# Routing rank arithmetic, order of the routing tables on the vector engine with a separate readiness semaphore, and start of the second weight loads

A Trainium2 kernel in raw Bass, reviewed for correctness before it was run.

## The reference

~~~python
import numpy as np
import jax
import jax.numpy as jnp
def _softmax(x, axis=-1):
    return jax.nn.softmax(x, axis=axis)
def _gelu(x):
    return jax.nn.gelu(x, approximate=True)
def _silu(x):
    return jax.nn.silu(x)
def _sigmoid(x):
    return jax.nn.sigmoid(x)
def _layernorm(x, axis=-1, eps=1e-05):
    m = jnp.mean(x, axis=axis, keepdims=True)
    v = jnp.var(x, axis=axis, keepdims=True)
    return (x - m) / jnp.sqrt(v + eps)
def _scatter_add(tgt, idx, src, axis=0):
    return tgt.at[idx].add(src)
def _segment_sum(src, seg, n):
    return jax.ops.segment_sum(src, seg, n)
kernel_name = 'mk_seq_postln_d1_jaxref_r4_8f288c'
def setup_inputs(seed: int=0):
    np.random.seed(seed)
    _w = jnp.asarray
    def _L0_attn_setup():
        import jax, jax.numpy as jnp
        import numpy as np
        B, T, D = (8, 1024, 256)
        def _ssm_scan(a_bc, bx):
            def combine(e1, e2):
                a1, u1 = e1
                a2, u2 = e2
                return (a1 * a2, a2 * u1 + u2)
            _, y = jax.lax.associative_scan(combine, (a_bc, bx), axis=1)
            return y
        key = jax.random.key(seed)
        k_x, k_a, k_b, k_w, k_bo = jax.random.split(key, 5)
        x = jax.random.normal(k_x, (B, T, D), dtype=jnp.float32)
        a = jax.random.normal(k_a, (D,), dtype=jnp.float32) * 0.5
        b = jax.random.normal(k_b, (D,), dtype=jnp.float32)
        w_out = jax.random.normal(k_w, (D, D), dtype=jnp.float32) * (1.0 / np.sqrt(D))
        b_out = jax.random.normal(k_bo, (D,), dtype=jnp.float32) * 0.01
        return {'x': x, 'a': a, 'b': b, 'w_out': w_out, 'b_out': b_out}
    _L0_attn_in = _L0_attn_setup()
    def _L0_ffn_setup():
        import jax, jax.numpy as jnp
        import numpy as np
        N_EXPERTS = 8
        TOP_K = 2
        key = jax.random.key(seed)
        k1, k2, k3, k4 = jax.random.split(key, 4)
        B, T, C, H, E = (2, 512, 256, 1024, N_EXPERTS)
        x = jax.random.normal(k1, (B, T, C), dtype=jnp.float32)
        router_w = jax.random.normal(k2, (E, C), dtype=jnp.float32) * 0.02
        w1 = jax.random.normal(k3, (E, C, H), dtype=jnp.float32) * (1.0 / np.sqrt(C))
        w2 = jax.random.normal(k4, (E, H, C), dtype=jnp.float32) * (1.0 / np.sqrt(H))
        return {'x': x, 'router_w': router_w, 'w1': w1, 'w2': w2}
    _L0_ffn_in = _L0_ffn_setup()
    _d = {'L0_attn_x': _L0_attn_in['x'], 'L0_attn_a': _L0_attn_in['a'], 'L0_attn_b': _L0_attn_in['b'], 'L0_attn_w_out': _L0_attn_in['w_out'], 'L0_attn_b_out': _L0_attn_in['b_out'], 'L0_ffn_router_w': _L0_ffn_in['router_w'], 'L0_ffn_w1': _L0_ffn_in['w1'], 'L0_ffn_w2': _L0_ffn_in['w2']}
    _x0 = _d['L0_attn_x']
    _d['L0_attn_x'] = jax.random.normal(jax.random.fold_in(jax.random.key(seed), 1), (8, 512, 256), dtype=_x0.dtype)
    del _x0
    return _d
def reference(L0_attn_x, L0_attn_a, L0_attn_b, L0_attn_w_out, L0_attn_b_out, L0_ffn_router_w, L0_ffn_w1, L0_ffn_w2):
    def _L0_attn_ref(x, a, b, w_out, b_out):
        import jax, jax.numpy as jnp
        import numpy as np
        B, T, D = (8, 1024, 256)
        def _ssm_scan(a_bc, bx):
            def combine(e1, e2):
                a1, u1 = e1
                a2, u2 = e2
                return (a1 * a2, a2 * u1 + u2)
            _, y = jax.lax.associative_scan(combine, (a_bc, bx), axis=1)
            return y
        ah = jnp.tanh(a)
        bx = b * x
        a_bc = jnp.broadcast_to(ah, x.shape)
        y = _ssm_scan(a_bc, bx)
        return jnp.einsum('btd,ed->bte', y, w_out) + b_out
    def _L0_ffn_ref(x, router_w, w1, w2):
        import jax, jax.numpy as jnp
        import numpy as np
        N_EXPERTS = 8
        TOP_K = 2
        B, T, C = x.shape
        E = N_EXPERTS
        xf = x.reshape(-1, C)
        logits = jnp.einsum('nc,ec->ne', xf, router_w)
        probs = jax.nn.softmax(logits, axis=-1)
        top_w, top_i = jax.lax.top_k(probs, TOP_K)
        top_w = top_w / jnp.sum(top_w, axis=-1, keepdims=True)
        comb = jnp.einsum('nk,nke->ne', top_w, jax.nn.one_hot(top_i, E, dtype=xf.dtype))
        h = jax.nn.gelu(jnp.einsum('nc,ech->enh', xf, w1), approximate=False)
        y = jnp.einsum('enh,ehc->enc', h, w2)
        out = jnp.einsum('ne,enc->nc', comb, y)
        return out.reshape(B, T, C)
    x = L0_attn_x
    x = _layernorm(x + _L0_attn_ref(x, L0_attn_a, L0_attn_b, L0_attn_w_out, L0_attn_b_out), axis=-1)
    x = _layernorm(x + _L0_ffn_ref(x, L0_ffn_router_w, L0_ffn_w1, L0_ffn_w2), axis=-1)
    return x
_drawn_inputs = setup_inputs
def setup_inputs(seed=0):
    import zlib
    import numpy as np
    out = dict(_drawn_inputs(seed))
    spreads = {}
    factors = {}
    for name, (base, spread) in spreads.items():
        noise = np.random.default_rng([zlib.crc32(name.encode()), seed]).standard_normal(out[name].shape)
        drawn = base * np.exp(spread * noise) if base else spread * noise
        out[name] = jnp.asarray(drawn.astype(out[name].dtype))
    for name, factor in factors.items():
        out[name] = (out[name] * factor).astype(out[name].dtype)
    return out
~~~

## The kernel before

This version passed the check below.

Parts that the change does not touch are left out, as marked.

~~~python
from contextlib import ExitStack
import concourse.bass as bass
from concourse import mybir
F32 = mybir.dt.float32
F16 = mybir.dt.float16
BF16 = mybir.dt.bfloat16
I32 = mybir.dt.int32
U32 = mybir.dt.uint32
ALU = mybir.AluOpType
ACT = mybir.ActivationFunctionType
AX = mybir.AxisListType
P = 128
EPS = 1e-5
XS = 2048.0
S_TOP = 16384.0
def later(c, ring=2):
    return not isinstance(c, int) or c >= ring
def skewed(eng, n, stages, first=0, last=0, there=None, unroll=2):
    looped = [s for s in stages if s[0] is not None]
    deepest = max(lag for lag, _ in looped)
    lo = max(deepest + 2, first)
    lo += -lo % unroll
# ... lines 23 to 41 left out
def build(nc, x, a, b, w_out, b_out, router_w, w1, w2, out, xh_rows, xs_rows, w_rows):
    B, S, D = x.shape
    E, _, H = w1.shape
    N = B * S
    NT = N // P
    DC = D // P
    HC = H // P
    K = 2
    CT = 2
    CH = CT * P
    NCH = N // CH
    RING = 4
    SUB = 2
    SL = SUB * P
    NJ = (K * N - E) // SL + E
    NQ = NJ * SUB
    LAST = 5
    FT = 4
    NF = NT // FT
    NH = NT // 2 * K
    WE = DC * H
# ... lines 63 to 69 left out
    with ExitStack() as ctx:
        def sb(name, shape, dt):
            return ctx.enter_context(nc.sbuf_tensor(name, shape, dt))
        def sem(name):
            return ctx.enter_context(nc.semaphore(name))
        def pair(name, n=2):
            return [sem(f"{name}{u}") for u in range(n)]
        bank = [ctx.enter_context(nc.psum_tensor(f"bank{i}", [P, 512], F32)) for i in range(8)]
        wbuf = [sb(f"wbuf{m}", [P, E + 1, WE], F32) for m in range(2)]
        spare = [w[:, 0, :] for w in wbuf]
        rows = [wbuf[1][:, E // 2 + 1 + i, :].rearrange("p (r k d) -> p r k d", r=RING, k=CT) for i in range(4)]
        wpart = [w[:, :, :].rearrange("p e n -> p (e n)").bitcast(F16) for w in wbuf]
        def w16(m, e, off, n):
            return wpart[m][:, bass.ds(e * (2 * WE) + off, n)]
        ident = sb("ident", [P, P], F32)
        ident16 = sb("ident16", [P, P], F16)
        before16 = sb("before16", [P, P], F16)
        ones16 = sb("ones16", [P, P], F16)
        rev = sb("rev", [P, NT, E], F32)
        keep = sb("keep", [P, E, NT], F32)
        tile_k = sb("tile_k", [P, E, NT // 2], F32)
        code = sb("code", [P, 2, NH], F16)
        iota_j = sb("iota_j", [P, NJ, E], F32)
        dump = sb("dump", [P, NQ], F32)
        one_e = sb("one_e", [P, E], F32)
        ab = sb("ab", [P, 2, DC], F32)
# ... lines 96 to 140 left out
        uny = sb("uny", [P, 1], F32)
        def rt(name, shape=(P, NT, E), dt=F32):
            return sb(name, list(shape), dt)
        ex, pr = rt("ex"), rt("pr")
        eq, oh1, oh2 = rt("eq"), rt("oh1"), rt("oh2")
        mx, sm, rs = rt("mx", (P, NT)), rt("sm", (P, NT)), rt("rs", (P, NT))
        p1, p2, k1 = rt("p1", (P, NT)), rt("p2", (P, NT)), rt("k1", (P, NT))
        wab = rt("wab", (P, K, NT))
        both = rt("both", (P, E, NT), F16)
        ptot, incl, slot = rt("ptot", (P, E, NT)), rt("incl", (P, E, NT)), rt("slot", (P, E, NT))
        cnt, nt, endt, base = rt("cnt", (P, E)), rt("nt", (P, E)), rt("endt", (P, E)), rt("base", (P, E))
        sl = rt("sl", (P, K, NT))
        sli, slr_i, slj_i = (rt(n, (P, K, NT), I32) for n in ("sli", "slr_i", "slj_i"))
        slr, slj = rt("slr", (P, NT * K), F16), rt("slj", (P, NT * K), F16)
        past = rt("past", (1, NJ, E))
        expf = rt("expf", (1, NJ))
        expert = rt("expert", (1, NJ + 1), I32)
        v0, vs, va, vneg, vk = (rt(n, (P, NQ)) for n in ("v0", "vs", "va", "vneg", "vk"))
        used = rt("used", (1, 1), I32)
        tok = rt("tok", (P, NQ))
        idx = rt("idx", (P, 3, NQ), U32)
        wabT = rt("wabT", (K * NT, P))
        taken[0] = 0
        row1h = parts([P, NH], F16)
        iota_r = part([P, NH], F16)
        col1h = parts([NQ, NH], F16)
        taken[0] = 0
        xg = parts([SUB, 2 * D], F16)
        xgT = parts([2 * DC, SL], F16)
        g = part([4, 512])
        hh = parts([HC, SL], F16)
        hl = parts([HC, SL], F16)
        ys = parts([SUB, D])
# ... lines 174 to 205 left out
        xh_stored = pair("xh_stored", RING)
        xs_stored = pair("xs_stored", RING)
        t2_done = sem("t2_done")
        xsT_done = sem("xsT_done")
# ... lines 210 to 218 left out
        dve_step = sem("dve_step")
        ex_in = sem("ex_in")
        ex_out = sem("ex_out")
        both_ready = sem("both_ready")
        rank_done = sem("rank_done")
        onehot_ready = sem("onehot_ready")
        onehot_used = sem("onehot_used")
        place_done = sem("place_done")
        route_ready = sem("route_ready")
        ix_ready = sem("ix_ready")
        iw_ready = sem("iw_ready")
        iy_ready = sem("iy_ready")
        wsl_loaded = pair("wsl_loaded")
        wabT_done = sem("wabT_done")
        wab_ready = sem("wab_ready")
        wabT_ready = sem("wabT_ready")
        w_stored = sem("w_stored")
        dump_ready = sem("dump_ready")
        xg_loaded = pair("xg_loaded")
# ... lines 238 to 263 left out
        def _(sp):
            def load_x(c, u, quarter):
                if later(c, RING):
                    sp.wait_ge(xT_done, c - 3)
                    apart(sp, xpb_done, c - 3)
                sp.dma_start(xin[u], x_c[bass.ds(c, 1)].rearrange("a p k d -> (a p) k d")
                             ).then_inc(x_loaded[u], 16)
            def load_matrix(m, e, loaded):
                place = wbuf[m][:, bass.ds(e + 1, 1), :].rearrange("p a (c n) -> p (a c) n", c=w_c[m].shape[2])
                sp.dma_start(place, w_c[m][bass.ds(e, 1)].rearrange("a p c n -> (a p) c n")
                             ).then_inc(loaded, 16)
            def load_w1(c, u, quarter):
                if u % 2 == 0:
                    e = quarter * 2 + u // 2
                    if later(e, 1):
                        apart(sp, w1_loaded, 16 * e)
                    load_matrix(0, e, w1_loaded)
            def load_w2(e):
                if e >= 2:
                    sp.wait_ge(w2_loaded[e % 2], 16 * (e // 2))
                load_matrix(1, e, w2_loaded[e % 2])
            skewed(sp, NCH, [(0, load_x), (4, load_w1)], unroll=RING)
            for e in range(E // 2):
                load_w2(e)
            sp.wait_ge(xT_done, NCH)
            sp.wait_ge(xpb_done, NCH)
            load_w2(4)
            sp.wait_ge(add_done, NCH)
            load_w2(5)
            sp.wait_ge(t2_done, NCH)
            sp.wait_ge(lo_done, NCH)
            for r in range(RING):
                sp.wait_ge(xs_stored[r], 16 * (NCH // RING))
            load_w2(6)
            for r in range(RING):
                sp.wait_ge(xh_stored[r], 16 * (NCH // RING))
            load_w2(7)
            sp.wait_ge(wabT_ready, 1)
            sp.dma_start(w_rows.rearrange("(n p) o -> n (p o)", p=P), wabT[:, :]).then_inc(w_stored, 16)
            def load_f(c, u, half):
                if later(c):
                    apart(sp, f_loaded[u], 16 * half)
                sp.dma_start(rf[:, bass.ds(c * FT, FT), :], xs_f[bass.ds(c, 1)].rearrange("a p k n -> (a p) k n")
                             ).then_inc(f_loaded[u], 16)
            def store_f(c, u, half):
# ... lines 309 to 311 left out
                sp.dma_start(out_f[bass.ds(c, 1)].rearrange("a p k d -> (a p) k d"),
                             of[:, bass.ds(c * FT, FT), :]).then_inc(f_stored[u], 16)
            sp.wait_ge(all_added, 1)
            skewed(sp, NF, [(0, load_f)])
            skewed(sp, NF, [(0, store_f)])
            for u in range(2):
                sp.wait_ge(f_stored[u], 16 * (NF // 2))
        @block.gpsimd
        def _(pool):
            made = [0]
            def fill(ins):
                made[0] += 1
                ins.then_inc(iota_made, 1)
                pool.wait_ge(iota_made, made[0])
            nc.gpsimd.memset(ones_ch, 1.0)
            nc.gpsimd.memset(eps1[:, :], EPS / XS ** 2)
            nc.gpsimd.memset(eps2[:, :], EPS * XS ** 2)
            fill(nc.gpsimd.memset(ident[:, :], 0.0))
            fill(nc.gpsimd.affine_select(out=ident[:, :], in_=ident[:, :], compare_op=ALU.not_equal, fill=1.0,
                                         base=0, pattern=[[-1, P]], channel_multiplier=1))
            nc.gpsimd.tensor_copy(ident16[:, :], ident[:, :]).then_inc(consts_made, 1)
            fill(nc.gpsimd.memset(ones16[:, :], 1.0))
            nc.gpsimd.affine_select(out=before16[:, :], in_=ones16[:, :], compare_op=ALU.is_gt, fill=0.0,
                                    base=0, pattern=[[1, P]], channel_multiplier=-1)
            loose = dict(allow_small_or_imprecise_dtypes=True)
            nc.gpsimd.iota(rev[:, :, :], pattern=[[0, NT], [-1, E]], base=E, channel_multiplier=0, **loose)
            nc.gpsimd.iota(tile_k[:, :, :], pattern=[[0, E], [SL, NT // 2]], base=0, channel_multiplier=0, **loose)
            nc.gpsimd.iota(iota_j[:, :, :], pattern=[[1, NJ], [0, E]], base=0, channel_multiplier=0, **loose)
            nc.gpsimd.iota(dump[:, :], pattern=[[0, NJ], [P, SUB]], base=N, channel_multiplier=1, **loose)
            nc.gpsimd.iota(code[:, 0, :], pattern=[[P, NT // 2], [0, K]], base=1, channel_multiplier=1, **loose)
            nc.gpsimd.iota(code[:, 1, :], pattern=[[-P, NT // 2], [0, K]], base=-1, channel_multiplier=-1, **loose)
            nc.gpsimd.memset(keep[:, :, 1:NT], 1.0)
            nc.gpsimd.memset(keep[:, :, 0:1], 0.0)
            nc.gpsimd.memset(one_e[:, :], 1.0).then_inc(consts_made, 1)
            def residual(c, u, quarter):
                pool.wait_ge(x_loaded[u], 16 * (quarter + 1))
                if later(c, RING):
                    pool.wait_ge(add_done, c - 3)
                nc.gpsimd.tensor_tensor(xpb[u], xin[u], bout, ALU.add).then_inc(xpb_done, 1)
            def low_part(c, u, quarter):
                pool.wait_ge(hi_done, c + 1)
                nc.gpsimd.tensor_tensor(xhl[u][:, :, D:2 * D], xs[u], xhl[u][:, :, 0:D], ALU.subtract
                                        ).then_inc(lo_done, 1)
            pool.wait_ge(small_loaded, 16 * 6)
            skewed(pool, NCH, [(0, residual), (4, low_part)], unroll=RING)
            loose = dict(allow_small_or_imprecise_dtypes=True)
            nc.gpsimd.iota(iota_r, pattern=[[1, P], [0, NH]], base=0, channel_multiplier=0, **loose
                           ).then_inc(consts_made, 1)
            pool.wait_ge(sqa_done, 1)
            nc.gpsimd.partition_all_reduce(sqa[:, :], sqm[:, :], P, bass.bass_isa.ReduceOp.max
                                           ).then_inc(sqa_done, 1)
            def column(idxs, kind, j, copied):
                nc.gpsimd.tensor_copy(idxs[:, :], idx[:, kind, bass.ds(j * SUB, SUB)]).then_inc(copied, 1)
                apart(pool, copied, j + 1)
            def gather(j, u, half):
# ... lines 367 to 376 left out
            def gather_w(j, u, half):
                if isinstance(j, int) and j == 0:
                    pool.wait_ge(w_stored, 16)
                if later(j):
                    apart(pool, wsl_loaded[u], 32 * half)
                column(iw[u], 1, j, iw_ready)
                if later(j):
                    apart(pool, ys_ready, SUB * (j - 1))
                for q in range(SUB):
                    nc.gpsimd.indirect_dma_start(
                        out=wsl[u][:, q:q + 1], out_offset=None, in_=w_rows,
                        in_offset=bass.IndirectOffsetOnAxis(ap=iw[u][:, q:q + 1], axis=0)
                        ).then_inc(wsl_loaded[u], 16)
            def scatter(j, u, half):
                if not isinstance(j, int) or j >= 1:
                    apart(pool, y_added, 32 * j)
                column(iy[u], 2, j, iy_ready)
                apart(pool, ys_ready, SUB * (j + 1))
                for q in range(SUB):
                    nc.gpsimd.indirect_dma_start(
                        out=xs_rows, out_offset=bass.IndirectOffsetOnAxis(ap=iy[u][:, q:q + 1], axis=0),
                        in_=ys[u][:, q, :], in_offset=None, compute_op=ALU.add).then_inc(y_added, 16)
            for r in range(RING):
                pool.wait_ge(xh_stored[r], 16 * (NCH // RING))
                pool.wait_ge(xs_stored[r], 16 * (NCH // RING))
            pool.wait_ge(route_ready, 1)
            pool.wait_ge(dump_ready, 16)
            tiles = tiles_used(pool)
            skewed(pool, NJ, [(0, gather), (3, scatter), (1, gather_w)], last=LAST, there=tiles)
            pool.wait_ge(y_added, tiles * 32)
            pool.sem_inc(all_added, 1)
        @block.tensor
        def _(pe):
            def transpose_x(c, u, quarter):
                pe.wait_ge(x_loaded[u], 16 * (quarter + 1))
                if later(c):
                    pe.wait_ge(bx_done, c - 1)
                for dc in range(DC):
                    for k in range(CT):
                        last = pe.transpose(bank[u % 2][:, dc * CH + k * P:dc * CH + (k + 1) * P],
                                            xin[u][:, k, dc * P:(dc + 1) * P], ident[:, :])
                last.then_inc(xT_done, 1)
# ... lines 419 to 428 left out
            def transpose_xs(c, u, quarter):
                pe.wait_ge(norm_done, c + 1)
                if later(c):
                    pe.wait_ge(xsT_done, c - 1)
# ... lines 433 to 437 left out
            def logits(c, r, quarter):
                u = r % 2
                pe.wait_ge(xsT_done, c + 1)
                for k in range(CT):
                    for dc in range(DC):
                        last = pe.matmul(bank[6][:, bass.ds((c * CT + k) * E, E)],
                                         xsT[u][:, dc * CH + k * P:dc * CH + (k + 1) * P],
                                         rwT[:, dc, :], start=(dc == 0), stop=(dc == DC - 1))
# ... lines 446 to 448 left out
            for dc in range(DC):
                for ec in range(DC):
                    pe.transpose(bank[7][:, dc * D + ec * P:dc * D + (ec + 1) * P],
                                 wo[:, ec, dc * P:(dc + 1) * P], ident[:, :])
                last = pe.transpose(bank[6][:, dc * E:(dc + 1) * E], rw[:, dc * P:(dc + 1) * P],
                                    ident[0:E, 0:E])
            last.then_inc(param_T, 1)
            pe.wait_ge(param_ready, 1)
            skewed(pe, NCH, [(0, transpose_x), (2, project), (4, transpose_xs), (5, logits)], unroll=RING)
            pe.wait_ge(both_ready, 1)
            pe.wait_ge(consts_made, 2)
            both_v = both[:, :, :].rearrange("p e t -> p (e t)")
            pe.matmul(bank[5][:, 0:E * NT], before16[:, :], both_v, start=True, stop=True)
            pe.matmul(bank[4][:, 0:E * NT], ones16[:, :], both_v, start=True, stop=True).then_inc(rank_done, 1)
            for h in range(2):
                pe.wait_ge(onehot_ready, h + 1)
                for n in range(NH):
                    last = pe.matmul(bank[n % K][:, 0:NQ], row1h[h][:, :, n], col1h[h][:, :, n],
                                     start=(h == 0 and n < K), stop=(h == 1 and n >= NH - K))
            last.then_inc(onehot_used, 1)
            pe.wait_ge(wab_ready, 1)
            pe.transpose(bank[2][0:K * NT, 0:P], wab[:, :, :].rearrange("p k t -> p (k t)"), ident[:, :]
                         ).then_inc(wabT_done, 1)
            def transpose_g(j, u, half):
                pe.wait_ge(xg_loaded[u], 32 * (half + 1))
                if later(j):
                    pe.wait_ge(xgT_ready, j - 1)
                t16 = bank[4 + u][:, :].bitcast(F16)
                for q in range(2 * DC):
                    for k in range(SUB):
# ... lines 479 to 498 left out
            def down(j, u, half):
                e = pe.value_load(expert[0:1, bass.ds(j, 1)], min_val=0, max_val=E - 1)
                if not isinstance(j, int) or j >= 1:
                    pe.wait_ge(ys_ready, SUB * j)
                for hc in range(HC):
                    if hc % 2 == 0:
                        pe.wait_ge(h_ready, 4 * j + hc // 2 + 1)
                    w_hi = w16(1, e, hc * D, D)
                    w_lo = w16(1, e, WE + hc * D, D)
                    for q in range(SUB):
                        c = slice(q * P, (q + 1) * P)
                        o = bank[6 + q][:, 0:D]
                        pe.matmul(o, hh[u][:, hc, c], w_hi, start=(hc == 0), stop=False)
                        pe.matmul(o, hh[u][:, hc, c], w_lo, start=False, stop=False)
                        last = pe.matmul(o, hl[u][:, hc, c], w_hi, start=False, stop=(hc == HC - 1))
                last.then_inc(down_done, 1)
            pe.wait_ge(route_ready, 1)
            skewed(pe, NJ, [(0, transpose_g), (1, up), (2, down)], last=LAST, there=tiles_used(pe))
        @block.scalar
        def _(act):
            def square(m, e, loaded, count):
                act.wait_ge(loaded, 16 * count)
                act.wait_ge(sq_done, m * E + e)
                act.activation(junk[:, :], wbuf[m][:, bass.ds(e + 1, 1), :].rearrange("p a n -> p (a n)"),
                               ACT.Square, accum_out=sq[:, m, bass.ds(e, 1)]).then_inc(sq_done, 1)
            def square_w1(c, u, quarter):
# ... lines 525 to 527 left out
            def scale_b(c, r, quarter):
# ... lines 529 to 532 left out
                for dc in range(DC):
                    last = act.activation(bx[u][:, dc, :], bank[u][:, dc * CH:(dc + 1) * CH], ACT.Copy,
                                          scale=ab[:, 1, dc:dc + 1])
                last.then_inc(bx_done, 1)
# ... lines 537 to 543 left out
            def high_part(c, u, quarter):
                act.wait_ge(norm_done, c + 1)
                if later(c, RING):
                    act.wait_ge(xh_stored[u], 16 * quarter)
                act.activation(xhl[u][:, :, 0:D], xs[u], ACT.Copy).then_inc(hi_done, 1)
            def store_x(c, u, quarter):
                act.wait_ge(norm_done, c + 1)
                act.dma_start(xs_c[bass.ds(c, 1)].rearrange("a p k n -> (a p) k n"), xs[u]
                              ).then_inc(xs_stored[u], 16)
# ... lines 553 to 556 left out
            def copy_xsT(c, r, quarter):
                u = r % 2
                act.wait_ge(t2_done, c + 1)
                if later(c):
                    act.wait_ge(logit_done, c - 1)
                act.activation(xsT[u], bank[4 + u][:, :], ACT.Copy).then_inc(xsT_done, 1)
            with nc.allow_non_contiguous_dma(reason="two vectors, one element a partition"):
                act.dma_start(ab[:, 0, :], a.rearrange("(c p) -> p c", p=P)).then_inc(small_loaded, 16)
# ... lines 565 to 593 left out
            def gelu(j, u, half):
                for q in range(4):
                    act.wait_ge(up_done, 4 * j + q + 1)
                    if not isinstance(j, int) or j >= 1:
                        act.wait_ge(h_ready, 4 * (j - 1) + q + 1)
                    act.activation(g[:, q, :], bank[q][:, :], ACT.Gelu, scale=unz[:, 0:1]
                                   ).then_inc(gelu_done, 1)
            def copy_y(j, u, half):
                act.wait_ge(down_done, j + 1)
                act.wait_ge(wsl_loaded[u], 32 * (half + 1))
                if later(j):
                    act.wait_ge(y_added, 32 * (j - 1))
                for q in range(SUB):
                    act.activation(ys[u][:, q, :], bank[6 + q][:, 0:D], ACT.Copy, scale=wsl[u][:, q:q + 1]
                                   ).then_inc(ys_ready, 1)
            split_high(1)
            act.wait_ge(route_ready, 1)
            skewed(act, NJ, [(0, gelu), (None, lambda s: split_high(s + 2)), (1, copy_y)], first=E - 2,
                   last=LAST, there=tiles_used(act))
            def f_deviation(c, u, half):
                act.wait_ge(f_mv, c + 1)
                if later(c):
                    act.wait_ge(f_rstd, c - 1)
                act.activation(fstd[u][:, :], fmv[u][:, :, 1], ACT.Sqrt, bias=eps2[:, 0:1]).then_inc(f_std, 1)
            def f_apply(c, u, half):
                apart(act, f_shift, c + 1)
# ... lines 620 to 626 left out
        def _(dve):
            def scan(c, r, quarter):
# ... lines 629 to 638 left out
                last.then_inc(scan_done, 1)
            def add(c, r, quarter):
                u = r % 2
                dve.wait_ge(proj_done, c + 1)
                dve.wait_ge(xpb_done, c + 1)
                dve.tensor_tensor(res[u][:, :, :].rearrange("p k d -> p (k d)"), bank[2 + u][:, :],
                                  xpb[r][:, :, :].rearrange("p k d -> p (k d)"), ALU.add).then_inc(add_done, 1)
            def statistics(c, r, quarter):
                u = r % 2
# ... lines 648 to 655 left out
            def normalise(c, r, quarter):
# ... lines 657 to 664 left out
                for k in range(CT):
                    last = dve.tensor_scalar(xs[r][:, k, :], res[u][:, k, :], mv[u][:, k, 0:1],
                                             rstd[u][:, k:k + 1], ALU.subtract, ALU.mult)
                last.then_inc(norm_done, 1)
            dve.wait_ge(th_ready, 1)
            dve.wait_ge(consts_made, 1)
# ... lines 671 to 684 left out
            def te(v):
                return v[:, :, :].rearrange("p e t -> p t e")
            dve.wait_ge(logit_done, NCH)
            dve.wait_ge(consts_made, 2)
            lg = bank[6][:, 0:NT * E].rearrange("p (t e) -> p t e", e=E)
            link(dve.tensor_reduce(mx[:, :], lg, AX.X, ALU.max))
            dve.tensor_tensor(ex[:, :, :], lg, over_e(mx), ALU.subtract).then_inc(ex_in, 1)
            dve.wait_ge(ex_out, 1)
            link(dve.tensor_reduce(sm[:, :], ex[:, :, :], AX.X, ALU.add))
            link(dve.reciprocal(rs[:, :], sm[:, :]))
            link(dve.tensor_tensor(pr[:, :, :], ex[:, :, :], over_e(rs), ALU.mult))
            link(dve.tensor_reduce(p1[:, :], pr[:, :, :], AX.X, ALU.max))
            link(dve.tensor_tensor(eq[:, :, :], pr[:, :, :], over_e(p1), ALU.is_equal))
            link(dve.tensor_tensor(eq[:, :, :], eq[:, :, :], rev[:, :, :], ALU.mult))
            link(dve.tensor_reduce(k1[:, :], eq[:, :, :], AX.X, ALU.max))
            link(dve.tensor_tensor(oh1[:, :, :], rev[:, :, :], over_e(k1), ALU.is_equal))
            link(dve.scalar_tensor_tensor(out=pr[:, :, :], in0=oh1[:, :, :], scalar=-4.0, in1=pr[:, :, :],
                                          op0=ALU.mult, op1=ALU.add))
            link(dve.tensor_reduce(p2[:, :], pr[:, :, :], AX.X, ALU.max))
            link(dve.tensor_tensor(eq[:, :, :], pr[:, :, :], over_e(p2), ALU.is_equal))
            link(dve.tensor_tensor(eq[:, :, :], eq[:, :, :], rev[:, :, :], ALU.mult))
            link(dve.tensor_reduce(k1[:, :], eq[:, :, :], AX.X, ALU.max))
            link(dve.tensor_tensor(oh2[:, :, :], rev[:, :, :], over_e(k1), ALU.is_equal))
            dve.tensor_tensor(te(both), oh1[:, :, :], oh2[:, :, :], ALU.add).then_inc(both_ready, 1)
            dve.wait_ge(rank_done, 1)
            link(dve.tensor_copy(ptot[:, :, :].rearrange("p e t -> p (e t)"), bank[4][:, 0:E * NT]))
            link(dve.tensor_tensor_scan(out=incl[:, :, :].rearrange("p e t -> p (e t)"),
                                        data0=keep[:, :, :].rearrange("p e t -> p (e t)"),
                                        data1=ptot[:, :, :].rearrange("p e t -> p (e t)"),
                                        initial=0.0, op0=ALU.mult, op1=ALU.add))
            link(dve.tensor_copy(cnt[:, :], incl[:, :, NT - 1]))
            few = slot[:, :, 0:NT // 2]
            link(dve.tensor_tensor(few, tile_k[:, :, :], cnt[:, :].unsqueeze(2).to_broadcast([P, E, NT // 2]),
                                   ALU.is_lt))
            link(dve.tensor_reduce(nt[:, :], few, AX.X, ALU.add))
            link(dve.tensor_scalar(nt[:, :], nt[:, :], 1.0, None, ALU.max))
            link(dve.tensor_tensor_scan(out=endt[:, :], data0=one_e[:, :], data1=nt[:, :], initial=0.0,
                                        op0=ALU.mult, op1=ALU.add))
            link(dve.tensor_tensor(base[:, :], endt[:, :], nt[:, :], ALU.subtract))
            link(dve.tensor_scalar(base[:, :], base[:, :], float(SL), None, ALU.mult))
            link(dve.tensor_tensor(incl[:, :, :], incl[:, :, :], ptot[:, :, :], ALU.subtract))
            link(dve.tensor_tensor(incl[:, :, :], incl[:, :, :], over_t(base), ALU.add))
            link(dve.tensor_tensor(slot[:, :, :].rearrange("p e t -> p (e t)"), bank[5][:, 0:E * NT],
                                   incl[:, :, :].rearrange("p e t -> p (e t)"), ALU.add))
            dve.tensor_tensor(eq[:, :, :], oh1[:, :, :], te(slot), ALU.mult)
            link(dve.tensor_tensor(ex[:, :, :], oh2[:, :, :], te(slot), ALU.mult))
            dve.tensor_reduce(sl[:, 0, :], eq[:, :, :], AX.X, ALU.add)
            link(dve.tensor_reduce(sl[:, 1, :], ex[:, :, :], AX.X, ALU.add))
            link(dve.tensor_copy(sli[:, :, :], sl[:, :, :]))
            dve.tensor_scalar(slr_i[:, :, :], sli[:, :, :], P - 1, None, ALU.bitwise_and)
            link(dve.tensor_scalar(slj_i[:, :, :], sli[:, :, :], 7, None, ALU.logical_shift_right))
            tk = "p (t k) -> p k t"
            dve.tensor_copy(slr[:, :].rearrange(tk, k=K), slr_i[:, :, :])
            link(dve.tensor_copy(slj[:, :].rearrange(tk, k=K), slj_i[:, :, :]))
            dve.wait_ge(consts_made, 3)
            for h in range(2):
                def over(v, n):
                    return v.unsqueeze(1).to_broadcast([P, n, NH])
                link(dve.tensor_tensor(col1h[h], iota_r[:, 0:NQ, :], over(slj[:, h * NH:(h + 1) * NH], NQ),
                                       ALU.is_equal))
# ... lines 745 to 747 left out
                if h == 0:
                    dve.wait_ge(sq_done, 2 * E)
                    dve.tensor_reduce(sqm[:, :], sq[:, :, :], AX.X, ALU.max).then_inc(sqa_done, 1)
            dve.wait_ge(top_done, 1)
            link(dve.tensor_scalar(top[:, :], top[:, :], 2.0 ** -40, None, ALU.max))
            link(dve.tensor_scalar(pow2[:, :].bitcast(I32), top[:, :].bitcast(I32), 0x7F800000, None,
                                   ALU.bitwise_and))
            link(dve.reciprocal(ipow2[:, :], pow2[:, :]))
            link(dve.tensor_scalar(ws[:, :], ipow2[:, :], S_TOP, None, ALU.mult))
            dve.tensor_scalar(unz[:, :], pow2[:, 0:1], 1.0 / (S_TOP * XS), None, ALU.mult)
            link(dve.tensor_scalar(hs[:, :], ipow2[:, 0:1], S_TOP / 256, None, ALU.mult))
            dve.scalar_tensor_tensor(out=uny[:, :], in0=pow2[:, 0:1], scalar=256 * XS / S_TOP ** 2,
                                     in1=pow2[:, 1:2], op0=ALU.mult, op1=ALU.mult).then_inc(scales_ready, 1)
            link(dve.tensor_tensor(sm[:, :], p1[:, :], p2[:, :], ALU.add))
            link(dve.reciprocal(rs[:, :], sm[:, :]))
            link(dve.tensor_scalar(rs[:, :], rs[:, :], uny[:, 0:1], None, ALU.mult))
            dve.tensor_tensor(wab[:, 0, :], p1[:, :], rs[:, :], ALU.mult)
            dve.tensor_tensor(wab[:, 1, :], p2[:, :], rs[:, :], ALU.mult).then_inc(wab_ready, 1)
            link(dve.tensor_tensor(past[:, :, :], iota_j[0:1, :, :],
                                   endt[0:1, :].unsqueeze(1).to_broadcast([1, NJ, E]), ALU.is_ge))
            link(dve.tensor_reduce(expf[:, :], past[:, :, :], AX.X, ALU.add))
            dve.tensor_scalar(used[:, :], endt[0:1, E - 1:E], float(NJ - LAST), None, ALU.max)
            dve.tensor_scalar(expert[:, 0:NJ], expf[:, :], float(E - 1), None, ALU.min)
            dve.wait_ge(wabT_done, 1)
            dve.tensor_copy(wabT[:, :], bank[2][0:K * NT, 0:P]).then_inc(wabT_ready, 1)
            def split_low(e):
                for m in range(2):
                    dve.wait_ge(whi_done, 2 * e + m + 1)
                    dve.scalar_tensor_tensor(out=w16(m, e, WE, WE), in0=wbuf[m][:, e + 1, :],
                                             scalar=ws[:, m:m + 1], in1=w16(m, e, 0, WE),
                                             op0=ALU.mult, op1=ALU.subtract).then_inc(w_ready, 1)
            dve.wait_ge(onehot_used, 1)
            link(dve.tensor_copy(v0[:, :], bank[0][:, 0:NQ]))
            dve.tensor_scalar(vk[:, :], bank[1][:, 0:NQ], 0.0, float(N), ALU.not_equal, ALU.mult)
            link(dve.tensor_tensor(vs[:, :], bank[1][:, 0:NQ], v0[:, :], ALU.add))
            dve.tensor_scalar(vneg[:, :], vs[:, :], 0.0, float(N // 2), ALU.is_lt, ALU.mult)
            dve.scalar_tensor_tensor(out=v0[:, :], in0=vs[:, :], scalar=0.0, in1=dump[:, :],
                                     op0=ALU.is_equal, op1=ALU.mult)
            link(dve.scalar_tensor_tensor(out=va[:, :], in0=vs[:, :], scalar=-1.0, in1=vs[:, :],
                                          op0=ALU.mult, op1=ALU.max))
            link(dve.tensor_tensor(va[:, :], va[:, :], vneg[:, :], ALU.add))
            link(dve.tensor_scalar(tok[:, :], va[:, :], -1.0, 0.0, ALU.add, ALU.max))
            dve.tensor_copy(idx[:, 0, :], tok[:, :])
            dve.tensor_tensor(idx[:, 1, :], tok[:, :], vk[:, :], ALU.add)
            dve.tensor_tensor(idx[:, 2, :], tok[:, :], v0[:, :], ALU.add).then_inc(route_ready, 1)
            split_low(0)
            def columns(j, u, half):
                dve.wait_ge(xgT_done, j + 1)
                if later(j):
                    dve.wait_ge(up_done, 4 * (j - 1))
                dve.tensor_copy(xgT[u].rearrange("p q s -> p (q s)"), bank[4 + u][:, :].bitcast(F16)
                                ).then_inc(xgT_ready, 1)
            def split(j, u, half):
                if later(j):
                    dve.wait_ge(down_done, j - 1)
                for q in range(4):
                    hi = hh[u][:, 2 * q:2 * q + 2, :].rearrange("p c s -> p (c s)")
                    lo = hl[u][:, 2 * q:2 * q + 2, :].rearrange("p c s -> p (c s)")
                    dve.wait_ge(gelu_done, 4 * j + q + 1)
                    dve.tensor_scalar(hi, g[:, q, :], hs[:, 0:1], None, ALU.mult).then_inc(hh_done, 1)
                    dve.wait_ge(hh_done, 4 * j + q + 1)
                    dve.scalar_tensor_tensor(out=lo, in0=g[:, q, :], scalar=hs[:, 0:1], in1=hi,
                                             op0=ALU.mult, op1=ALU.subtract).then_inc(h_ready, 1)
            skewed(dve, NJ, [(0, columns), (1, split), (None, lambda s: split_low(s + 1))], first=E - 1,
                   last=LAST, there=tiles_used(dve))
            def f_statistics(c, u, half):
                apart(dve, f_loaded[u], 16 * (half + 1))
# ... lines 815 to 833 left out
_INS = ["L0_attn_x", "L0_attn_a", "L0_attn_b", "L0_attn_w_out", "L0_attn_b_out", "L0_ffn_router_w", "L0_ffn_w1",
        "L0_ffn_w2"]
def kernel(**inputs):
# ... lines 837 to 841 left out
    for name in _INS:
        v = np.ascontiguousarray(inputs[name])
        arrays[name] = v
        args.append(nc.dram_tensor(name, v.shape, mybir.dt.from_np(v.dtype), kind="ExternalInput").ap())
    B, S, D = inputs["L0_attn_x"].shape
    args.append(nc.dram_tensor("out", (B, S, D), F32, kind="ExternalOutput").ap())
    args.append(nc.dram_tensor("xh_rows", (B * S, 2 * D), F16, kind="Internal").ap())
    args.append(nc.dram_tensor("xs_rows", (B * S + 256, D), F32, kind="Internal").ap())
    args.append(nc.dram_tensor("w_rows", (2 * B * S, 1), F32, kind="Internal").ap())
# ... lines 851 to 854 left out
~~~

## The change

The change shortens the serial vector-engine chain that turns top-2 choices into slots. A matrix of −1 for p ≥ i makes one matmul yield "tokens before, minus the tile total", so the inclusive scan can read its PSUM bank directly, and `ptot`, its copy and its subtraction go away. The tile-to-expert tables and the weight transpose copy move behind the index computation, and the tables get their own semaphore, `tables_ready`, for the engines that need them. The sync engine also holds back the `w2` loads until most chunks are normalised, leaving DMA bandwidth to the first phase.

~~~diff
--- before.py
+++ after.py
@@ -82,9 +82,10 @@
         def w16(m, e, off, n):
             return wpart[m][:, bass.ds(e * (2 * WE) + off, n)]
         ident = sb("ident", [P, P], F32)
         ident16 = sb("ident16", [P, P], F16)
-        before16 = sb("before16", [P, P], F16)
+        minus16 = sb("minus16", [P, P], F16)
+        from16 = sb("from16", [P, P], F16)
         ones16 = sb("ones16", [P, P], F16)
         rev = sb("rev", [P, NT, E], F32)
         keep = sb("keep", [P, E, NT], F32)
         tile_k = sb("tile_k", [P, E, NT // 2], F32)
@@ -146,9 +147,9 @@
         mx, sm, rs = rt("mx", (P, NT)), rt("sm", (P, NT)), rt("rs", (P, NT))
         p1, p2, k1 = rt("p1", (P, NT)), rt("p2", (P, NT)), rt("k1", (P, NT))
         wab = rt("wab", (P, K, NT))
         both = rt("both", (P, E, NT), F16)
-        ptot, incl, slot = rt("ptot", (P, E, NT)), rt("incl", (P, E, NT)), rt("slot", (P, E, NT))
+        incl, slot = rt("incl", (P, E, NT)), rt("slot", (P, E, NT))
         cnt, nt, endt, base = rt("cnt", (P, E)), rt("nt", (P, E)), rt("endt", (P, E)), rt("base", (P, E))
         sl = rt("sl", (P, K, NT))
         sli, slr_i, slj_i = (rt(n, (P, K, NT), I32) for n in ("sli", "slr_i", "slj_i"))
         slr, slj = rt("slr", (P, NT * K), F16), rt("slj", (P, NT * K), F16)
@@ -224,8 +225,9 @@
         onehot_ready = sem("onehot_ready")
         onehot_used = sem("onehot_used")
         place_done = sem("place_done")
         route_ready = sem("route_ready")
+        tables_ready = sem("tables_ready")
         ix_ready = sem("ix_ready")
         iw_ready = sem("iw_ready")
         iy_ready = sem("iy_ready")
         wsl_loaded = pair("wsl_loaded")
@@ -282,8 +284,9 @@
                 if e >= 2:
                     sp.wait_ge(w2_loaded[e % 2], 16 * (e // 2))
                 load_matrix(1, e, w2_loaded[e % 2])
             skewed(sp, NCH, [(0, load_x), (4, load_w1)], unroll=RING)
+            sp.wait_ge(norm_done, NCH - RING)
             for e in range(E // 2):
                 load_w2(e)
             sp.wait_ge(xT_done, NCH)
             sp.wait_ge(xpb_done, NCH)
@@ -329,11 +332,12 @@
             fill(nc.gpsimd.memset(ident[:, :], 0.0))
             fill(nc.gpsimd.affine_select(out=ident[:, :], in_=ident[:, :], compare_op=ALU.not_equal, fill=1.0,
                                          base=0, pattern=[[-1, P]], channel_multiplier=1))
             nc.gpsimd.tensor_copy(ident16[:, :], ident[:, :]).then_inc(consts_made, 1)
-            fill(nc.gpsimd.memset(ones16[:, :], 1.0))
-            nc.gpsimd.affine_select(out=before16[:, :], in_=ones16[:, :], compare_op=ALU.is_gt, fill=0.0,
-                                    base=0, pattern=[[1, P]], channel_multiplier=-1)
+            nc.gpsimd.memset(ones16[:, :], 1.0)
+            fill(nc.gpsimd.memset(minus16[:, :], -1.0))
+            nc.gpsimd.affine_select(out=from16[:, :], in_=minus16[:, :], compare_op=ALU.is_ge, fill=0.0,
+                                    base=0, pattern=[[-1, P]], channel_multiplier=1)
             loose = dict(allow_small_or_imprecise_dtypes=True)
             nc.gpsimd.iota(rev[:, :, :], pattern=[[0, NT], [-1, E]], base=E, channel_multiplier=0, **loose)
             nc.gpsimd.iota(tile_k[:, :, :], pattern=[[0, E], [SL, NT // 2]], base=0, channel_multiplier=0, **loose)
             nc.gpsimd.iota(iota_j[:, :, :], pattern=[[1, NJ], [0, E]], base=0, channel_multiplier=0, **loose)
@@ -400,8 +404,9 @@
                 pool.wait_ge(xh_stored[r], 16 * (NCH // RING))
                 pool.wait_ge(xs_stored[r], 16 * (NCH // RING))
             pool.wait_ge(route_ready, 1)
             pool.wait_ge(dump_ready, 16)
+            pool.wait_ge(tables_ready, 1)
             tiles = tiles_used(pool)
             skewed(pool, NJ, [(0, gather), (3, scatter), (1, gather_w)], last=LAST, there=tiles)
             pool.wait_ge(y_added, tiles * 32)
             pool.sem_inc(all_added, 1)
@@ -457,9 +462,9 @@
             skewed(pe, NCH, [(0, transpose_x), (2, project), (4, transpose_xs), (5, logits)], unroll=RING)
             pe.wait_ge(both_ready, 1)
             pe.wait_ge(consts_made, 2)
             both_v = both[:, :, :].rearrange("p e t -> p (e t)")
-            pe.matmul(bank[5][:, 0:E * NT], before16[:, :], both_v, start=True, stop=True)
+            pe.matmul(bank[5][:, 0:E * NT], from16[:, :], both_v, start=True, stop=True)
             pe.matmul(bank[4][:, 0:E * NT], ones16[:, :], both_v, start=True, stop=True).then_inc(rank_done, 1)
             for h in range(2):
                 pe.wait_ge(onehot_ready, h + 1)
                 for n in range(NH):
@@ -511,9 +516,9 @@
                         pe.matmul(o, hh[u][:, hc, c], w_hi, start=(hc == 0), stop=False)
                         pe.matmul(o, hh[u][:, hc, c], w_lo, start=False, stop=False)
                         last = pe.matmul(o, hl[u][:, hc, c], w_hi, start=False, stop=(hc == HC - 1))
                 last.then_inc(down_done, 1)
-            pe.wait_ge(route_ready, 1)
+            pe.wait_ge(tables_ready, 1)
             skewed(pe, NJ, [(0, transpose_g), (1, up), (2, down)], last=LAST, there=tiles_used(pe))
         @block.scalar
         def _(act):
             def square(m, e, loaded, count):
@@ -606,9 +611,9 @@
                 for q in range(SUB):
                     act.activation(ys[u][:, q, :], bank[6 + q][:, 0:D], ACT.Copy, scale=wsl[u][:, q:q + 1]
                                    ).then_inc(ys_ready, 1)
             split_high(1)
-            act.wait_ge(route_ready, 1)
+            act.wait_ge(tables_ready, 1)
             skewed(act, NJ, [(0, gelu), (None, lambda s: split_high(s + 2)), (1, copy_y)], first=E - 2,
                    last=LAST, there=tiles_used(act))
             def f_deviation(c, u, half):
                 act.wait_ge(f_mv, c + 1)
@@ -706,12 +711,11 @@
             link(dve.tensor_reduce(k1[:, :], eq[:, :, :], AX.X, ALU.max))
             link(dve.tensor_tensor(oh2[:, :, :], rev[:, :, :], over_e(k1), ALU.is_equal))
             dve.tensor_tensor(te(both), oh1[:, :, :], oh2[:, :, :], ALU.add).then_inc(both_ready, 1)
             dve.wait_ge(rank_done, 1)
-            link(dve.tensor_copy(ptot[:, :, :].rearrange("p e t -> p (e t)"), bank[4][:, 0:E * NT]))
             link(dve.tensor_tensor_scan(out=incl[:, :, :].rearrange("p e t -> p (e t)"),
                                         data0=keep[:, :, :].rearrange("p e t -> p (e t)"),
-                                        data1=ptot[:, :, :].rearrange("p e t -> p (e t)"),
+                                        data1=bank[4][:, 0:E * NT],
                                         initial=0.0, op0=ALU.mult, op1=ALU.add))
             link(dve.tensor_copy(cnt[:, :], incl[:, :, NT - 1]))
             few = slot[:, :, 0:NT // 2]
             link(dve.tensor_tensor(few, tile_k[:, :, :], cnt[:, :].unsqueeze(2).to_broadcast([P, E, NT // 2]),
@@ -721,9 +725,8 @@
             link(dve.tensor_tensor_scan(out=endt[:, :], data0=one_e[:, :], data1=nt[:, :], initial=0.0,
                                         op0=ALU.mult, op1=ALU.add))
             link(dve.tensor_tensor(base[:, :], endt[:, :], nt[:, :], ALU.subtract))
             link(dve.tensor_scalar(base[:, :], base[:, :], float(SL), None, ALU.mult))
-            link(dve.tensor_tensor(incl[:, :, :], incl[:, :, :], ptot[:, :, :], ALU.subtract))
             link(dve.tensor_tensor(incl[:, :, :], incl[:, :, :], over_t(base), ALU.add))
             link(dve.tensor_tensor(slot[:, :, :].rearrange("p e t -> p (e t)"), bank[5][:, 0:E * NT],
                                    incl[:, :, :].rearrange("p e t -> p (e t)"), ALU.add))
             dve.tensor_tensor(eq[:, :, :], oh1[:, :, :], te(slot), ALU.mult)
@@ -762,15 +765,8 @@
             link(dve.reciprocal(rs[:, :], sm[:, :]))
             link(dve.tensor_scalar(rs[:, :], rs[:, :], uny[:, 0:1], None, ALU.mult))
             dve.tensor_tensor(wab[:, 0, :], p1[:, :], rs[:, :], ALU.mult)
             dve.tensor_tensor(wab[:, 1, :], p2[:, :], rs[:, :], ALU.mult).then_inc(wab_ready, 1)
-            link(dve.tensor_tensor(past[:, :, :], iota_j[0:1, :, :],
-                                   endt[0:1, :].unsqueeze(1).to_broadcast([1, NJ, E]), ALU.is_ge))
-            link(dve.tensor_reduce(expf[:, :], past[:, :, :], AX.X, ALU.add))
-            dve.tensor_scalar(used[:, :], endt[0:1, E - 1:E], float(NJ - LAST), None, ALU.max)
-            dve.tensor_scalar(expert[:, 0:NJ], expf[:, :], float(E - 1), None, ALU.min)
-            dve.wait_ge(wabT_done, 1)
-            dve.tensor_copy(wabT[:, :], bank[2][0:K * NT, 0:P]).then_inc(wabT_ready, 1)
             def split_low(e):
                 for m in range(2):
                     dve.wait_ge(whi_done, 2 * e + m + 1)
                     dve.scalar_tensor_tensor(out=w16(m, e, WE, WE), in0=wbuf[m][:, e + 1, :],
@@ -789,8 +785,15 @@
             link(dve.tensor_scalar(tok[:, :], va[:, :], -1.0, 0.0, ALU.add, ALU.max))
             dve.tensor_copy(idx[:, 0, :], tok[:, :])
             dve.tensor_tensor(idx[:, 1, :], tok[:, :], vk[:, :], ALU.add)
             dve.tensor_tensor(idx[:, 2, :], tok[:, :], v0[:, :], ALU.add).then_inc(route_ready, 1)
+            link(dve.tensor_tensor(past[:, :, :], iota_j[0:1, :, :],
+                                   endt[0:1, :].unsqueeze(1).to_broadcast([1, NJ, E]), ALU.is_ge))
+            link(dve.tensor_reduce(expf[:, :], past[:, :, :], AX.X, ALU.add))
+            dve.tensor_scalar(used[:, :], endt[0:1, E - 1:E], float(NJ - LAST), None, ALU.max)
+            dve.tensor_scalar(expert[:, 0:NJ], expf[:, :], float(E - 1), None, ALU.min).then_inc(tables_ready, 1)
+            dve.wait_ge(wabT_done, 1)
+            dve.tensor_copy(wabT[:, :], bank[2][0:K * NT, 0:P]).then_inc(wabT_ready, 1)
             split_low(0)
             def columns(j, u, half):
                 dve.wait_ge(xgT_done, j + 1)
                 if later(j):
~~~

## The check

The check is the build for the chip, then a run in the instruction-level simulator with its race detector on. The run must end, and the outputs must be finite and agree with the reference within bounds. The ways it can end:

A. it passes
B. a data race: two accesses to the same memory (SBUF, PSUM or DRAM) that nothing orders, a PSUM bank conflict among them
C. a semaphore race: a wait that different increments can meet, or an increment or clear that is not ordered with a wait and can change what the wait sees
D. deadlock or hang: instructions wait on each other for ever, whether the build finds the cycle, the simulator stops, or the run times out
E. NaN or inf turns up in an output or on the way
F. wrong values: finite, but they differ from the reference by more than the check allows
G. a read of memory that was never written or still holds another tile's data, or an access out of bounds
H. the build refuses the kernel: no space, an operand or instruction that the hardware rules do not allow, or a check of the builder such as low-precision accumulation
I. the chip stops the program with an error

## The review, before the run

**Rank algebra.** `from16[p,i]` is −1 where p − i ≥ 0, so bank 5 holds −Σ_{p≥i} = before − total. Previously slot = before + (incl − ptot) + base. Now slot = (before − total) + incl + base, with total equal to `ptot`. The values are small integers, exact in fp16 operands and fp32 PSUM. Safe.

**Scan from PSUM.** `data1=bank[4][:, 0:E * NT]` is 256 fp32 columns and the only PSUM input. `keep` is in SBUF, and `rank_done` orders the read after both matmuls. Safe.

**Constants.** `minus16` is written through `fill`, so `affine_select` reads it after a wait. `ones16` loses its own wait, but only PE reads it, after `consts_made` ≥ 2. A later Pool instruction raises that count, as for `rev` and `keep`. Space shrinks: 1 KiB per partition goes with `ptot`, 256 B comes with `minus16`.

**`sp.wait_ge(norm_done, NCH - RING)`.** NCH = 4096/256 = 16, so the wait is for 12 of 16 increments, all from DVE. Every `x` and `w1` load is issued before it. The visible steps towards normalisation need no `w2`, and `square` orders all `w1` squares ahead of `w2`. No cycle seen.

**`tables_ready`.** There is one increment, on the `expert` write. Pool, PE and ACT wait for 1 before `tiles_used`. It follows `route_ready` in DVE order, so replacing that wait on PE and ACT loses nothing about `idx`, banks 0/1 or the overlaid one-hot buffers.

**Bank 2.** The `wabT` copy now comes after `tables_ready`, so that semaphore no longer protects bank 2 from `up`. `up` must still consume `xgT`, written by DVE in `columns(0)`, and the low weights from `split_low(0)`. Both follow the copy on DVE. Assuming the hidden body waits for `xgT_ready` and `w_ready`, this is ordered. `transpose_g` touches banks 4/5, whose DVE readers are finished by then.

**`w_rows`.** `wabT_ready` → SP store → `w_stored` → `gather_w`. Unchanged apart from time.

**`used` read on DVE itself.** This is the least trustworthy place. DVE also calls `tiles_used(dve)`, an argument of its last routed `skewed`, so the load of `used` into a register is issued before any stage of that loop.

Previously, `used` was followed by `link(dve.tensor_copy(v0...))`, `link(...vs...)`, two links on `va` and one on `tok`. Each presumably raises `dve_step` and waits for it, and in-order completion made `used` finished before the load.

Now all of those links precede `used`. After it come:
- `expert`, which raises `tables_ready`; DVE never waits on it;
- `dve.wait_ge(wabT_done, 1)`, raised by PE after waits that need nothing later from DVE than `wab_ready`, so it proves nothing about `used`;
- the `wabT` copy, which raises `wabT_ready` for SP;
- `split_low(0)`, which waits `whi_done` 1 and 2. Those come from ACT's split of expert 0, which runs before ACT waits for `tables_ready`, and it raises `w_ready`.

No wait on a semaphore raised by `used` or by a later DVE instruction remains between the write and the load. The Trainium skill's VectorE page says the drain between DVE ops does not make a same-engine read-after-write safe without a semaphore. A register load runs on the sequencer, which can run ahead of the datapath.

The rest of the file agrees: every visible DVE read of a DVE result has `link` or an explicit wait, such as `hh_done`. A `dve.wait_ge(tables_ready, 1)` before the load would close it. The remaining doubt is the hidden body of `tiles_used` and how the detector treats register loads. A wait inside it on an older semaphore such as `route_ready` would not help, since that fires before `used`.

Chances: A 25%, B 62%, C 2%, D 3%, E 1%, F 2%, G 3%, H 2%, I 0%.

Forecast: B.

## The result

The version failed with a data race.

~~~text
RaceCondition: Single-core race (core 0)
READ(used) without proper synchronization with prior op WRITE(used) which is DVE instruction #231, but this READ is only synchronized with DVE instructions through #230.
Prior Instruction I-7557 : DVE TensorScalarPtr wait:S[dve_step]>=47 out=[dt.int32@used_set:[[1, 1], [1, 1]]] in=[dt.float32@endt_set+7:[[8, 1], [1, 1]], 34] op0=AluOpType.max reverse0=False op1=AluOpType.bypass reverse1=False apply_transpose=False is_tensor_scalar_addr=False is_scalar_tensor_tensor=False is_tensor_tensor_scan=False negate_second_output=False 
Current Instruction I-7566 : DVE TensorLoad out=[R[DVE_tmp_load_used_7565]] in=[dt.int32@used_set:[[1, 1], [1, 1]]] 
~~~

## The repair

A later version passed the same check. Against the failing version:

~~~diff
--- before.py
+++ after.py
@@ -399,19 +399,18 @@
                 for q in range(SUB):
                     nc.gpsimd.indirect_dma_start(
                         out=xs_rows, out_offset=bass.IndirectOffsetOnAxis(ap=iy[u][:, q:q + 1], axis=0),
                         in_=ys[u][:, q, :], in_offset=None, compute_op=ALU.add).then_inc(y_added, 16)
             for r in range(RING):
                 pool.wait_ge(xh_stored[r], 16 * (NCH // RING))
                 pool.wait_ge(xs_stored[r], 16 * (NCH // RING))
             pool.wait_ge(route_ready, 1)
             pool.wait_ge(dump_ready, 16)
-            pool.wait_ge(tables_ready, 1)
             tiles = tiles_used(pool)
             skewed(pool, NJ, [(0, gather), (3, scatter), (1, gather_w)], last=LAST, there=tiles)
             pool.wait_ge(y_added, tiles * 32)
             pool.sem_inc(all_added, 1)
         @block.tensor
         def _(pe):
             def transpose_x(c, u, quarter):
                 pe.wait_ge(x_loaded[u], 16 * (quarter + 1))
                 if later(c):
@@ -606,19 +605,19 @@
             def copy_y(j, u, half):
                 act.wait_ge(down_done, j + 1)
                 act.wait_ge(wsl_loaded[u], 32 * (half + 1))
                 if later(j):
                     act.wait_ge(y_added, 32 * (j - 1))
                 for q in range(SUB):
                     act.activation(ys[u][:, q, :], bank[6 + q][:, 0:D], ACT.Copy, scale=wsl[u][:, q:q + 1]
                                    ).then_inc(ys_ready, 1)
             split_high(1)
-            act.wait_ge(tables_ready, 1)
+            act.wait_ge(route_ready, 1)
             skewed(act, NJ, [(0, gelu), (None, lambda s: split_high(s + 2)), (1, copy_y)], first=E - 2,
                    last=LAST, there=tiles_used(act))
             def f_deviation(c, u, half):
                 act.wait_ge(f_mv, c + 1)
                 if later(c):
                     act.wait_ge(f_rstd, c - 1)
                 act.activation(fstd[u][:, :], fmv[u][:, :, 1], ACT.Sqrt, bias=eps2[:, 0:1]).then_inc(f_std, 1)
             def f_apply(c, u, half):
                 apart(act, f_shift, c + 1)
@@ -718,18 +717,19 @@
                                         initial=0.0, op0=ALU.mult, op1=ALU.add))
             link(dve.tensor_copy(cnt[:, :], incl[:, :, NT - 1]))
             few = slot[:, :, 0:NT // 2]
             link(dve.tensor_tensor(few, tile_k[:, :, :], cnt[:, :].unsqueeze(2).to_broadcast([P, E, NT // 2]),
                                    ALU.is_lt))
             link(dve.tensor_reduce(nt[:, :], few, AX.X, ALU.add))
             link(dve.tensor_scalar(nt[:, :], nt[:, :], 1.0, None, ALU.max))
             link(dve.tensor_tensor_scan(out=endt[:, :], data0=one_e[:, :], data1=nt[:, :], initial=0.0,
                                         op0=ALU.mult, op1=ALU.add))
+            dve.tensor_scalar(used[:, :], endt[0:1, E - 1:E], float(NJ - LAST), None, ALU.max)
             link(dve.tensor_tensor(base[:, :], endt[:, :], nt[:, :], ALU.subtract))
             link(dve.tensor_scalar(base[:, :], base[:, :], float(SL), None, ALU.mult))
             link(dve.tensor_tensor(incl[:, :, :], incl[:, :, :], over_t(base), ALU.add))
             link(dve.tensor_tensor(slot[:, :, :].rearrange("p e t -> p (e t)"), bank[5][:, 0:E * NT],
                                    incl[:, :, :].rearrange("p e t -> p (e t)"), ALU.add))
             dve.tensor_tensor(eq[:, :, :], oh1[:, :, :], te(slot), ALU.mult)
             link(dve.tensor_tensor(ex[:, :, :], oh2[:, :, :], te(slot), ALU.mult))
             dve.tensor_reduce(sl[:, 0, :], eq[:, :, :], AX.X, ALU.add)
             link(dve.tensor_reduce(sl[:, 1, :], ex[:, :, :], AX.X, ALU.add))
@@ -783,19 +783,18 @@
                                           op0=ALU.mult, op1=ALU.max))
             link(dve.tensor_tensor(va[:, :], va[:, :], vneg[:, :], ALU.add))
             link(dve.tensor_scalar(tok[:, :], va[:, :], -1.0, 0.0, ALU.add, ALU.max))
             dve.tensor_copy(idx[:, 0, :], tok[:, :])
             dve.tensor_tensor(idx[:, 1, :], tok[:, :], vk[:, :], ALU.add)
             dve.tensor_tensor(idx[:, 2, :], tok[:, :], v0[:, :], ALU.add).then_inc(route_ready, 1)
             link(dve.tensor_tensor(past[:, :, :], iota_j[0:1, :, :],
                                    endt[0:1, :].unsqueeze(1).to_broadcast([1, NJ, E]), ALU.is_ge))
             link(dve.tensor_reduce(expf[:, :], past[:, :, :], AX.X, ALU.add))
-            dve.tensor_scalar(used[:, :], endt[0:1, E - 1:E], float(NJ - LAST), None, ALU.max)
             dve.tensor_scalar(expert[:, 0:NJ], expf[:, :], float(E - 1), None, ALU.min).then_inc(tables_ready, 1)
             dve.wait_ge(wabT_done, 1)
             dve.tensor_copy(wabT[:, :], bank[2][0:K * NT, 0:P]).then_inc(wabT_ready, 1)
             split_low(0)
             def columns(j, u, half):
                 dve.wait_ge(xgT_done, j + 1)
                 if later(j):
                     dve.wait_ge(up_done, 4 * (j - 1))
                 dve.tensor_copy(xgT[u].rearrange("p q s -> p (q s)"), bank[4 + u][:, :].bitcast(F16)
~~~

## Which parts matter

Each of these was run through the same check:

- the repair without its part at lines 408 to 408 (from `pool.wait_ge(tables_ready, 1)`) of the failing version: passed the check
- the repair without its part at lines 615 to 615 (from `act.wait_ge(tables_ready, 1)`) of the failing version: passed the check
- only the part of the repair at lines 408 to 408 (from `pool.wait_ge(tables_ready, 1)`) of the failing version: read memory that it had not written, or went out of bounds ("RuntimeError: Attempt to read data for sbuf tensor used (id: 77) accessed memory that's uninitialized")
- only the part of the repair at lines 792 to 792 (from `dve.tensor_scalar(used[:, :], endt[0:1, E - 1:E], float(NJ - LAST), No`) of the failing version: read memory that it had not written, or went out of bounds ("RuntimeError: Attempt to read data for sbuf tensor used (id: 77) accessed memory that's uninitialized")
- the repair without its part at lines 727 to 727 (from `link(dve.tensor_tensor(base[:, :], endt[:, :], nt[:, :], ALU.subtract)`) of the failing version: read memory that it had not written, or went out of bounds ("RuntimeError: Attempt to read data for sbuf tensor used (id: 77) accessed memory that's uninitialized")
- the repair without its part at lines 792 to 792 (from `dve.tensor_scalar(used[:, :], endt[0:1, E - 1:E], float(NJ - LAST), No`) of the failing version: failed with a data race ("RaceCondition: Single-core race (core 0) / WRITE(used) without proper synchronization with prior op READ(used) which is Pool_sequencer instruction #92, but this WRITE is only synchronized with Pool_sequencer instructions through #86. / Prior Instruction I-421 :  PL TensorLoad wait:S[dump_ready]>=16 out=[R[Pool_tmp_load_used_420]] in=[dt.int32@used_set:[[1, 1], [1, 1]]] ")

## Why

**The fault.** The change moved the write `dve.tensor_scalar(used[:, :], endt[0:1, E - 1:E], float(NJ - LAST), None, ALU.max)` from before the index computation to after it. DVE itself reads `used` later, through the `tiles_used(dve)` argument of its routed `skewed`. The body of `tiles_used` is left out, but the tool shows the read as a `DVE TensorLoad` into `R[DVE_tmp_load_used_7565]`.

**Order on DVE in the failing version:**
1. The linked `past` comparison.
2. The linked `expf` reduction.
3. The write of `used`. It carries `wait:S[dve_step]>=47`, the wait left by the preceding `link`. This is #231, and the message's 34 is `NJ - LAST` = 39 − 5.
4. The write of `expert`, which raises `tables_ready`.
5. `dve.wait_ge(wabT_done, 1)` and the `wabT` copy.
6. `split_low(0)`, which waits on `whi_done`.
7. The register load of `used`.

The last wait on DVE's own progress is the one attached to #231, and it covers everything up to #230. Neither `wabT_done` nor `whi_done` depends on #231. `tables_ready` is raised after #231, but only Pool, PE and ACT wait for it. That is the tool's sentence: synchronised "through #230".

In the version before, five linked instructions (`v0`, `vs`, `va` twice, `tok`) stood between the write and the load, so the load was ordered without any wait of its own.

**What removes it.** Two parts act together: the new write placed right after the linked `endt` scan, and the removal of the late write. From the new place the linked `base` operations and many later links follow, so DVE has waited on its own later instructions long before the load. The write also precedes the `idx` instruction that raises `route_ready`, so engines that wait on that semaphore see `used` as well. This is real ordering and a cure.

The runs bear out both halves:
- Without the new write, and likewise with only the late write removed, nothing writes `used`, and the check stops on an uninitialised read.
- With the late write kept beside the early one, Pool reads `used` after `route_ready` and `dump_ready`. The late write comes after `route_ready` in DVE order, with nothing to place it after that read. The result is a race of a write against an earlier read.

**What does not matter.** Dropping `pool.wait_ge(tables_ready, 1)` and putting ACT back on `route_ready` are not part of the cure. The repair passes without either one; leaving out both at once is not run. They rely on `used` now being written before `route_ready` is raised. Alone, the Pool edit reads uninitialised `used`, since `route_ready` then fires before the write. The message does not name the reader, but Pool is the only engine whose own waits that edit changes.

PE keeps `tables_ready`, because `up` loads `expert`.

**Not settled.** `dve.wait_ge(tables_ready, 1)` before the load in the failing version might have sufficed; not run. The new matmul matrix, the scan from PSUM and the `norm_done` wait stay in the repaired version, which passes.

## On a chip

It could do harm: a stale `used` could make DVE handle a different number of tiles from the other engines. The Trainium skill's VectorE page says the drain between DVE ops does not make a same-engine read-after-write safe, but what it measured was datapath reads, with one intervening op enough to remove the staleness. No chip run of this register load is shown, so how often it would bite is open.

## The review in hindsight

The forecast and the cause were both right. What decided it was treating DVE as a consumer of its own table: the review saw that `tiles_used(dve)` loads `used`, then listed every wait between the moved write and that load and asked of each who raises it. "No wait on a semaphore raised by `used` or by a later DVE instruction remains between the write and the load" is the tool's message in other words.

It also explained why the earlier version passed, by counting the links that had followed the write, and it saw that a wait on `route_ready` would not help. Its proposed `dve.wait_ge(tables_ready, 1)` is a different repair from the one that passed, and is not run. No real flaw shows in the parts the runs decide.

## What to carry to other kernels

When a write moves later within one engine's stream, look for readers on that same engine, register loads for loop bounds included, and list the waits left between the write and each read. Discount a wait whose increment depends, directly or through other engines, on neither the completion of that write nor that of a later instruction on the same engine's datapath; an increment that the sequencer raises alone, with no wait or drain before it that covers the write, shows dispatch, not completion. A new ready semaphore that only the other engines wait for does not by itself order the producing engine's own reads. When a write moves earlier, remove the old one too: a duplicate can race with a reader that the early write has already released.
